# A change to a kernel

A Trainium2 kernel in Tile. Each change is traced through the code before it is run; then its result is given, and at the end why.

## The inputs

From the reference program:

~~~python
kernel_name = 'mk_conv_attn_hybrid_d2_conv_nchw384_d136e6'
~~~

The reference program's inputs, by name, type and shape:

~~~text
x: float32 [4, 384, 32, 32]
L0_conv_x_proj_weight: float32 [4, 44, 384]
L0_conv_dt_projs_weight: float32 [4, 384, 12]
L0_conv_dt_projs_bias: float32 [4, 384]
L0_conv_A_logs: float32 [1536, 16]
L0_conv_Ds: float32 [1536]
L0_conv_ln_weight: float32 [384]
L0_conv_ln_bias: float32 [384]
L1_attn_Wq: float32 [384, 384]
L1_attn_Wk: float32 [384, 384]
L1_attn_Wv: float32 [384, 384]
L1_ffn_gate_w: float32 [384, 4]
L1_ffn_gate_b: float32 [4]
L1_ffn_w1: float32 [4, 384, 1536]
L1_ffn_b1: float32 [4, 1536]
L1_ffn_w2: float32 [4, 1536, 384]
L1_ffn_b2: float32 [4, 384]
~~~

## The kernel

This version passes the check below.

~~~python
from contextlib import ExitStack
import concourse.bass as bass
import concourse.tile as tile
from concourse import mybir
from concourse.masks import make_identity
from concourse._compat import with_exitstack
F32 = mybir.dt.float32
AF = mybir.ActivationFunctionType
ALU = mybir.AluOpType
AX = mybir.AxisListType
PSUM = bass.MemoryType.PSUM
DRAM = bass.MemoryType.DRAM
P = 128
B = 4
C = 384
M = C // P
HW = 32
L = HW * HW
NH = L // 512
K = 4
N = 16
R = 12
E = 4
HID = 4 * C
NF = HID // P
BC0 = 32
XD = BC0 + 2 * N
NEG = -1.0e30
DJ = 32
NI = P // DJ
NQ = N // NI
NJ = P // DJ
NG = C // DJ
PAIRS = ((0, 2), (1, 3))
@with_exitstack
def hybrid_kernel(
    ctx: ExitStack,
    tc: tile.TileContext,
    x: bass.AP,
    w_x: bass.AP,
    w_dt: bass.AP,
    dt_bias: bass.AP,
    a_logs: bass.AP,
    d_skip: bass.AP,
    ln_w: bass.AP,
    ln_b: bass.AP,
    wq: bass.AP,
    wk: bass.AP,
    wv: bass.AP,
    gate_w: bass.AP,
    gate_b: bass.AP,
    w1: bass.AP,
    b1: bass.AP,
    w2: bass.AP,
    b2: bass.AP,
    group: bass.AP,
    out: bass.AP,
):
    nc = tc.nc
    const = ctx.enter_context(tc.tile_pool(name="const", bufs=1))
    dram = ctx.enter_context(tc.tile_pool(name="dram", bufs=1, space=DRAM))
    ident = const.tile([P, P], F32, tag="ident", name="ident")
    make_identity(nc, ident)
    mean_w = const.tile([P, P], F32, tag="mean_w", name="mean_w")
    nc.vector.memset(mean_w, 1.0 / C)
    eps = const.tile([P, 1], F32, tag="eps", name="eps")
    nc.vector.memset(eps, 1e-5)
    x1 = [dram.tile([P, M, L], F32, tag=f"x1_{b}", name=f"x1_{b}") for b in range(B)]
    def layernorm(psum, tmp, dst, src, name):
        mu = psum.tile([P, 512], F32, tag="pm", name=f"mu_{name}")
        for c in range(M):
            nc.tensor.matmul(mu, mean_w, src[:, c, :], start=(c == 0), stop=(c == M - 1))
        nc.vector.tensor_tensor(
            dst, src, mu.unsqueeze(1).to_broadcast([P, M, 512]), ALU.subtract
        )
        sq = tmp.tile([P, M, 512], F32, tag="ln_sq", name=f"sq_{name}")
        nc.scalar.activation(sq, dst, AF.Square)
        var = psum.tile([P, 512], F32, tag="pm", name=f"var_{name}")
        for c in range(M):
            nc.tensor.matmul(var, mean_w, sq[:, c, :], start=(c == 0), stop=(c == M - 1))
        rstd = tmp.tile([P, 512], F32, tag="ln_rstd", name=f"rstd_{name}")
        nc.scalar.activation(rstd, var, AF.Sqrt, bias=eps)
        nc.vector.reciprocal(rstd, rstd)
        nc.vector.tensor_tensor(
            dst, dst, rstd.unsqueeze(1).to_broadcast([P, M, 512]), ALU.mult
        )
    with ExitStack() as ph:
        wts = ph.enter_context(tc.tile_pool(name="s_w", bufs=1))
        one = ph.enter_context(tc.tile_pool(name="s_one", bufs=1))
        two = ph.enter_context(tc.tile_pool(name="s_two", bufs=2))
        bcp = ph.enter_context(tc.tile_pool(name="s_bc", bufs=3))
        dtp = ph.enter_context(tc.tile_pool(name="s_dt", bufs=6))
        hp = ph.enter_context(tc.tile_pool(name="s_h", bufs=4))
        scr = ph.enter_context(tc.tile_pool(name="s_scr", bufs=4, space=DRAM))
        ps_y = ph.enter_context(tc.tile_pool(name="s_psy", bufs=1, space=PSUM))
        ps_b = ph.enter_context(tc.tile_pool(name="s_psb", bufs=2, space=PSUM))
        ps_m = ph.enter_context(tc.tile_pool(name="s_psm", bufs=2, space=PSUM))
        def load_x(b):
            xn = one.tile([P, M, L], F32, tag="xn", name=f"xn_{b}")
            nc.sync.dma_start(xn, x[b].rearrange("(m p) l -> p m l", p=P))
            return xn
        first_x = load_x(0)
        grp = wts.tile([P, M, C], F32, tag="grp", name="grp")
        nc.scalar.dma_start(grp, group.rearrange("(c p) d -> p c d", p=P))
        wx = wts.tile([P, M, K, XD], F32, tag="wx", name="wx")
        nc.scalar.dma_start(wx, w_x.rearrange("(c p) k j -> p c k j", p=P))
        wdt = wts.tile([R, K, C], F32, tag="wdt", name="wdt")
        nc.scalar.dma_start(wdt, w_dt)
        dtb = wts.tile([P, K, M], F32, tag="dtb", name="dtb")
        nc.scalar.dma_start(dtb, dt_bias)
        lnw = wts.tile([P, M], F32, tag="lnw", name="lnw")
        nc.scalar.dma_start(lnw, ln_w)
        lnb = wts.tile([P, M], F32, tag="lnb", name="lnb")
        nc.scalar.dma_start(lnb, ln_b)
        dsk = wts.tile([P, M, K], F32, tag="dsk", name="dsk")
        nc.scalar.dma_start(dsk, d_skip)
        dsum = wts.tile([P, M], F32, tag="dsum", name="dsum")
        nc.vector.tensor_reduce(dsum, dsk, AX.X, ALU.add)
        a_raw = wts.tile([P, K * NG, N], F32, tag="a_raw", name="a_raw")
        for i in range(NI):
            nc.scalar.dma_start(
                a_raw[i * DJ : (i + 1) * DJ], a_logs.rearrange("(g d) n -> d g n", d=DJ)
            )
        a4 = wts.tile([P, K * NG, NQ], F32, tag="a4", name="a4")
        for i in range(NI):
            s = slice(i * DJ, (i + 1) * DJ)
            nc.vector.tensor_copy(
                a4[s], a_raw[s].rearrange("p g (q i) -> p g q i", i=NI)[:, :, :, i]
            )
        nc.scalar.activation(a4, a4, AF.Exp)
        nc.vector.tensor_scalar_mul(a4, a4, -1.0)
        sel = wts.tile([P, DJ], F32, tag="sel", name="sel")
        nc.vector.tensor_reduce(sel, ident.rearrange("p (i d) -> p d i", d=DJ), AX.X, ALU.add)
        def groupnorm(b, xn):
            st = two.tile([P, M, NH, 6], F32, tag="gn_st", name=f"gn_st_{b}")
            mv = two.tile([P, M, 2], F32, tag="gn_mv", name=f"gn_mv_{b}")
            for m in range(M):
                for h in range(NH):
                    nc.vector.bn_stats(st[:, m, h, :], xn[:, m, h * 512 : (h + 1) * 512])
                nc.vector.bn_aggr(mv[:, m, :], st[:, m].rearrange("p h s -> p (h s)"))
            def over_group(v, name):
                ps = ps_m.tile([P, 512], F32, tag="pm", name=f"gn_{name}_{b}")
                for m in range(M):
                    for c in range(M):
                        nc.tensor.matmul(
                            ps[:, m : m + 1],
                            grp[:, c, m * P : (m + 1) * P],
                            v[:, c : c + 1],
                            start=(c == 0),
                            stop=(c == M - 1),
                        )
                return ps[:, :M]
            mean_c = two.tile([P, M], F32, tag="gn_mc", name=f"gn_mc_{b}")
            nc.vector.tensor_copy(mean_c, mv[:, :, 0])
            mean = two.tile([P, M], F32, tag="gn_mean", name=f"gn_mean_{b}")
            nc.vector.tensor_copy(mean, over_group(mean_c, "mean"))
            dev = two.tile([P, M], F32, tag="gn_dev", name=f"gn_dev_{b}")
            nc.vector.tensor_sub(dev, mean_c, mean)
            nc.vector.tensor_mul(dev, dev, dev)
            nc.vector.tensor_add(dev, dev, mv[:, :, 1])
            rstd = two.tile([P, M], F32, tag="gn_rstd", name=f"gn_rstd_{b}")
            nc.scalar.activation(rstd, over_group(dev, "var"), AF.Sqrt, bias=eps)
            nc.vector.reciprocal(rstd, rstd)
            xt = one.tile([P, M, L], F32, tag="xt", name=f"xt_{b}")
            for m in range(M):
                nc.vector.tensor_scalar(
                    xn[:, m, :], xn[:, m, :], mean[:, m : m + 1], rstd[:, m : m + 1],
                    ALU.subtract, ALU.mult,
                )
                nc.scalar.copy(
                    xt[:, m, :].rearrange("p (w h) -> p w h", h=HW),
                    xn[:, m, :].rearrange("p (h w) -> p w h", w=HW),
                )
            return xt
        pend = {}
        def project_x(b, k):
            u = state[b][0] if k % 2 == 0 else state[b][1]
            xd = two.tile([XD, L], F32, tag=f"xd{k // 2}", name=f"xd_{b}_{k}")
            for h in range(NH):
                s = bass.ts(h, 512)
                ps = ps_m.tile([P, 512], F32, tag="pm", name=f"pxd_{b}_{k}_{h}")
                for c in range(M):
                    nc.tensor.matmul(
                        ps[:XD, :], wx[:, c, k, :], u[:, c, s], start=(c == 0), stop=(c == M - 1)
                    )
                nc.scalar.copy(xd[:, s], ps[:XD, :])
            rows = scr.tile([2, N, L], F32, tag="rows", name=f"rows_{b}_{k}")
            nc.sync.dma_start(rows.rearrange("j n l -> (j n) l"), xd[BC0:XD, :])
            dts = scr.tile([2, C, L], F32, tag="dts", name=f"dts_{b}_{k}")
            pend[b, k] = (u, xd, rows, dts)
        def project_dt(b, k, m):
            u, xd, rows, dts = pend[b, k]
            dt = two.tile([P, 2, L], F32, tag="dt", name=f"dt_{b}_{k}_{m}")
            for h in range(NH):
                s = bass.ts(h, 512)
                ps = ps_m.tile([P, 512], F32, tag="pm", name=f"pdt_{b}_{k}_{m}_{h}")
                nc.tensor.matmul(
                    ps, wdt[:, k, m * P : (m + 1) * P], xd[:R, s], start=True, stop=True
                )
                nc.scalar.activation(dt[:, 0, s], ps, AF.Softplus, bias=dtb[:, k, m : m + 1])
            nc.vector.tensor_mul(dt[:, 1, :], dt[:, 0, :], u[:, m, :])
            nc.scalar.dma_start(
                dts[:, m * P : (m + 1) * P, :].rearrange("j p l -> p j l"), dt
            )
        def spread_dt(b, k, g):
            dts = pend[b, k][3]
            out_ = []
            for j, tag in enumerate(("dt4", "du4")):
                t = dtp.tile([P, L], F32, tag=tag, name=f"{tag}_{b}_{k}_{g}")
                src = dts[j, g * DJ : (g + 1) * DJ, :]
                src = bass.AP(tensor=src.tensor, offset=src.offset, ap=[[0, NI], *src.ap])
                nc.sync.dma_start(t, src)
                out_.append(t)
            return out_
        def spread_bc(b, k, m, q):
            rows = pend[b, k][2]
            bc = bcp.tile([P, 2, L], F32, tag="bc", name=f"bc_{b}_{k}_{m}_{q}")
            for j in range(2):
                src = rows[j, q * NI : (q + 1) * NI, :]
                src = bass.AP(
                    tensor=src.tensor, offset=src.offset, ap=[src.ap[0], [0, DJ], src.ap[1]]
                )
                nc.sync.dma_start(bc[:, j, :], src)
            return bc
        def unit(b, k, m, q, j, dt4, du4, bc, y, first, last):
            g = m * NJ + j
            step = -1 if k >= 2 else 1
            name = f"{b}_{k}_{g}_{q}"
            da = two.tile([P, L], F32, tag="da", name=f"da_{name}")
            nc.scalar.activation(da, dt4, AF.Exp, scale=a4[:, k * NG + g, q : q + 1])
            v = ps_b.tile([P, L], F32, tag="v", name=f"v_{name}")
            nc.vector.tensor_tensor(v, du4, bc[:, 0, :], ALU.mult)
            h = hp.tile([P, L], F32, tag="h", name=f"h_{name}")
            nc.vector.tensor_tensor_scan(
                h[:, ::step], da[:, ::step], v[:, ::step], 0.0, op0=ALU.mult, op1=ALU.add
            )
            nc.gpsimd.tensor_tensor(h, h, bc[:, 1, :], ALU.mult)
            for half in range(NH):
                s = bass.ts(half, 512)
                nc.tensor.matmul(
                    y[j * DJ : (j + 1) * DJ, s], sel, h[:, s], start=first, stop=last,
                    tile_position=(0, j * DJ),
                )
        state = {}
        def ready_image(b):
            xn = first_x if b == 0 else load_x(b)
            state[b] = (xn, groupnorm(b, xn))
        def finish(b, yb, xr):
            for h in range(NH):
                s = bass.ts(h, 512)
                layernorm(ps_m, one, yb[:, :, s], yb[:, :, s], f"l0_{b}_{h}")
            for m in range(M):
                nc.scalar.activation(
                    yb[:, m, :], yb[:, m, :], AF.Gelu,
                    bias=lnb[:, m : m + 1], scale=lnw[:, m : m + 1],
                )
                nc.vector.tensor_add(xr[:, m, :], xr[:, m, :], yb[:, m, :])
            nc.scalar.dma_start(x1[b], xr)
        def preparation(b, pair):
            todo = []
            if pair == 0:
                todo.append(lambda: ready_image(b))
            ks = PAIRS[pair]
            for k in ks:
                todo.append(lambda k=k: project_x(b, k))
            for m in range(M):
                for k in ks:
                    todo.append(lambda k=k, m=m: project_dt(b, k, m))
            return todo
        stages = [(b, pair) for b in range(B) for pair in range(2)]
        todo = []
        for f in preparation(*stages[0]):
            f()
        yb = {}
        xr = {}
        for si, (b, pair) in enumerate(stages):
            if si + 1 < len(stages):
                todo.extend(preparation(*stages[si + 1]))
            count = 0
            for m in range(M):
                y = ps_y.tile([P, L], F32, tag="y", name=f"y_{b}_{pair}_{m}")
                for k in PAIRS[pair]:
                    dt4 = [spread_dt(b, k, m * NJ + j) for j in range(NJ)]
                    for q in range(NQ):
                        bc = spread_bc(b, k, m, q)
                        for j in range(NJ):
                            unit(
                                b, k, m, q, j, *dt4[j], bc, y,
                                k == PAIRS[pair][0] and q == 0, k == PAIRS[pair][1] and q == NQ - 1,
                            )
                            count += 1
                            if count % 8 == 4 and todo:
                                todo.pop(0)()
                if pair == 0:
                    if m == 0:
                        yb[b] = one.tile([P, M, L], F32, tag="yb", name=f"yb_{b}")
                        xr[b] = one.tile([P, M, L], F32, tag="xr", name=f"xr_{b}")
                        nc.scalar.dma_start(xr[b], x[b].rearrange("(m p) l -> p m l", p=P))
                    nc.vector.scalar_tensor_tensor(
                        yb[b][:, m, :], state[b][0][:, m, :], dsum[:, m : m + 1], y,
                        ALU.mult, ALU.add,
                    )
                else:
                    v = yb[b][:, m, :].rearrange("p (h w) -> p h w", w=HW)
                    nc.vector.tensor_tensor(
                        v, v, y.rearrange("p (w h) -> p h w", h=HW), ALU.add
                    )
            if pair == 1:
                todo.insert(0, lambda b=b: finish(b, yb[b], xr[b]))
        for f in todo:
            f()
    keep = ctx.enter_context(tc.tile_pool(name="keep", bufs=1))
    t2 = keep.tile([P, M, B * L], F32, tag="t2", name="t2")
    with ExitStack() as ph:
        wts = ph.enter_context(tc.tile_pool(name="a_w", bufs=1))
        one = ph.enter_context(tc.tile_pool(name="a_one", bufs=1))
        two = ph.enter_context(tc.tile_pool(name="a_two", bufs=2))
        small = ph.enter_context(tc.tile_pool(name="a_small", bufs=4))
        ps_m = ph.enter_context(tc.tile_pool(name="a_psm", bufs=2, space=PSUM))
        ps_s = ph.enter_context(tc.tile_pool(name="a_pss", bufs=2, space=PSUM))
        ps_t = ph.enter_context(tc.tile_pool(name="a_pst", bufs=1, space=PSUM))
        ps_o = ph.enter_context(tc.tile_pool(name="a_pso", bufs=1, space=PSUM))
        wqkv = wts.tile([P, 3, M, C], F32, tag="wqkv", name="wqkv")
        for j, src in enumerate((wq, wk, wv)):
            nc.scalar.dma_start(wqkv[:, j], src.rearrange("(c p) d -> p c d", p=P))
        causal = wts.tile([P, P], F32, tag="causal", name="causal")
        nc.gpsimd.memset(causal, 0.0)
        nc.gpsimd.affine_select(
            out=causal, in_=causal, compare_op=ALU.is_ge, fill=NEG, base=0,
            pattern=[[-1, P]], channel_multiplier=1,
        )
        scale = float(C) ** -0.5
        def load_t(b):
            xb = two.tile([P, M, L], F32, tag="xb", name=f"xb_{b}")
            nc.sync.dma_start(xb, x1[b])
            return xb
        nxt = load_t(0)
        for b in range(B):
            xb = nxt
            if b + 1 < B:
                nxt = load_t(b + 1)
            xn = one.tile([P, M, L], F32, tag="axn", name=f"axn_{b}")
            for h in range(NH):
                s = bass.ts(h, 512)
                layernorm(ps_m, two, xn[:, :, s], xb[:, :, s], f"at_{b}_{h}")
            qt = one.tile([P, M, L], F32, tag="qt", name=f"qt_{b}")
            kt = one.tile([P, M, L], F32, tag="kt", name=f"kt_{b}")
            for j, dst in ((0, qt), (1, kt)):
                for m in range(M):
                    for h in range(NH):
                        s = bass.ts(h, 512)
                        ps = ps_m.tile([P, 512], F32, tag="pm", name=f"pqk_{b}_{j}_{m}_{h}")
                        for c in range(M):
                            nc.tensor.matmul(
                                ps, wqkv[:, j, c, m * P : (m + 1) * P], xn[:, c, s],
                                start=(c == 0), stop=(c == M - 1),
                            )
                        if j == 0:
                            nc.scalar.copy(dst[:, m, s], ps)
                        else:
                            nc.vector.tensor_copy(dst[:, m, s], ps)
            vt = one.tile([P, L // P, C], F32, tag="vt", name=f"vt_{b}")
            for i in range(L // P):
                ps = ps_m.tile([P, 512], F32, tag="pm", name=f"pv_{b}_{i}")
                for c in range(M):
                    nc.tensor.matmul(
                        ps[:, :C], xn[:, c, i * P : (i + 1) * P], wqkv[:, 2, c, :],
                        start=(c == 0), stop=(c == M - 1),
                    )
                nc.vector.tensor_copy(vt[:, i, :], ps[:, :C])
            for h in range(NH):
                pt = two.tile([P, L // P, 512], F32, tag="pt", name=f"pt_{b}_{h}")
                for q in range(4):
                    i = 4 * h + q
                    wd = (i + 1) * P
                    ss = ps_s.tile([P, L], F32, tag="ss", name=f"ss_{b}_{i}")
                    for o in range(0, wd, 512):
                        e = min(wd, o + 512)
                        for c in range(M):
                            nc.tensor.matmul(
                                ss[:, o:e], qt[:, c, i * P : (i + 1) * P], kt[:, c, o:e],
                                start=(c == 0), stop=(c == M - 1),
                            )
                    nc.vector.tensor_add(ss[:, i * P : wd], ss[:, i * P : wd], causal)
                    nb = small.tile([P, 1], F32, tag="nb", name=f"nb_{b}_{i}")
                    nc.vector.tensor_reduce(nb, ss[:, :wd], AX.X, ALU.max)
                    nc.vector.tensor_scalar_mul(nb, nb, -scale)
                    pr = two.tile([P, L], F32, tag="pr", name=f"pr_{b}_{i}")
                    rs = small.tile([P, 1], F32, tag="rs", name=f"rs_{b}_{i}")
                    nc.scalar.activation(
                        pr[:, :wd], ss[:, :wd], AF.Exp, bias=nb, scale=scale, accum_out=rs
                    )
                    nc.vector.reciprocal(rs, rs)
                    nc.vector.tensor_scalar_mul(pr[:, :wd], pr[:, :wd], rs)
                    for j0 in range(0, i + 1, 4):
                        nj = min(4, i + 1 - j0)
                        tp = ps_t.tile([P, 4, P], F32, tag="tp", name=f"tp_{b}_{i}_{j0}")
                        for j in range(nj):
                            nc.tensor.transpose(
                                tp[:, j, :], pr[:, (j0 + j) * P : (j0 + j + 1) * P], ident
                            )
                        nc.any.tensor_copy(
                            pt[:, j0 : j0 + nj, q * P : (q + 1) * P], tp[:, :nj, :]
                        )
                nj = 4 * h + 4
                for m in range(M):
                    po = ps_o.tile([P, 512], F32, tag="po", name=f"po_{b}_{h}_{m}")
                    for j in range(nj):
                        o = max(0, j - 4 * h) * P
                        nc.tensor.matmul(
                            po[:, o:], vt[:, j, m * P : (m + 1) * P], pt[:, j, o:],
                            start=(j == 0), stop=(j == nj - 1),
                        )
                    nc.vector.tensor_add(
                        t2[:, m, b * L + h * 512 : b * L + (h + 1) * 512],
                        xb[:, m, h * 512 : (h + 1) * 512], po,
                    )
    with ExitStack() as ph:
        one = ph.enter_context(tc.tile_pool(name="f_one", bufs=1))
        two = ph.enter_context(tc.tile_pool(name="f_two", bufs=2))
        wp = ph.enter_context(tc.tile_pool(name="f_w", bufs=2))
        hid = ph.enter_context(tc.tile_pool(name="f_h", bufs=4))
        ps_m = ph.enter_context(tc.tile_pool(name="f_psm", bufs=1, space=PSUM))
        ps_h = ph.enter_context(tc.tile_pool(name="f_psh", bufs=3, space=PSUM))
        ps_o = ph.enter_context(tc.tile_pool(name="f_pso", bufs=4, space=PSUM))
        gw = one.tile([P, M, E], F32, tag="gw", name="gw")
        nc.scalar.dma_start(gw, gate_w.rearrange("(c p) e -> p c e", p=P))
        gb = one.tile([P, E], F32, tag="gb", name="gb")
        nc.scalar.dma_start(gb, gate_b.partition_broadcast(P))
        b1s = one.tile([P, E, NF], F32, tag="b1s", name="b1s")
        nc.scalar.dma_start(b1s, b1)
        b2s = one.tile([P, E, M], F32, tag="b2s", name="b2s")
        nc.scalar.dma_start(b2s, b2)
        def load_expert(e):
            w1s = wp.tile([P, M, HID], F32, tag="w1s", name=f"w1s_{e}")
            nc.sync.dma_start(w1s, w1[e].rearrange("(c p) f -> p c f", p=P))
            w2s = wp.tile([P, NF, C], F32, tag="w2s", name=f"w2s_{e}")
            nc.sync.dma_start(w2s, w2[e].rearrange("(f p) d -> p f d", p=P))
            return w1s, w2s
        weights = {0: load_expert(0), 1: load_expert(1)}
        NT = B * L
        NC = NT // 512
        NTT = NT // P
        xn = one.tile([P, M, NT], F32, tag="fxn", name="fxn")
        sc = one.tile([P, NTT, E], F32, tag="sc", name="sc")
        for h in range(NC):
            s = bass.ts(h, 512)
            layernorm(ps_m, two, xn[:, :, s], t2[:, :, s], f"ff_{h}")
            pg = ps_h.tile([P, 512], F32, tag="ph", name=f"pg_{h}")
            for q in range(4):
                i = 4 * h + q
                for c in range(M):
                    nc.tensor.matmul(
                        pg[:, q * E : (q + 1) * E], xn[:, c, i * P : (i + 1) * P], gw[:, c, :],
                        start=(c == 0), stop=(c == M - 1),
                    )
            nc.vector.tensor_tensor(
                sc[:, 4 * h : 4 * h + 4, :],
                pg[:, : 4 * E].rearrange("p (q e) -> p q e", e=E),
                gb.unsqueeze(1).to_broadcast([P, 4, E]),
                ALU.add,
            )
        def spread(v):
            return v.unsqueeze(2).to_broadcast([P, NTT, E])
        red = one.tile([P, NTT], F32, tag="red", name="red")
        nc.vector.tensor_reduce(red, sc, AX.X, ALU.max)
        nc.vector.tensor_tensor(sc, sc, spread(red), ALU.subtract)
        nc.scalar.activation(sc, sc, AF.Exp)
        nc.vector.tensor_reduce(red, sc, AX.X, ALU.add)
        nc.vector.reciprocal(red, red)
        nc.vector.tensor_tensor(sc, sc, spread(red), ALU.mult)
        cnt = one.tile([P, NTT, E], F32, tag="cnt", name="cnt")
        cmp = one.tile([P, NTT, E], F32, tag="cmp", name="cmp")
        nc.vector.memset(cnt, 0.0)
        for d in range(E):
            other = sc[:, :, d : d + 1]
            if d > 0:
                nc.vector.tensor_tensor(
                    cmp[:, :, :d], other.to_broadcast([P, NTT, d]), sc[:, :, :d], ALU.is_gt
                )
                nc.vector.tensor_add(cnt[:, :, :d], cnt[:, :, :d], cmp[:, :, :d])
            if d < E - 1:
                nc.vector.tensor_tensor(
                    cmp[:, :, d + 1 :], other.to_broadcast([P, NTT, E - 1 - d]),
                    sc[:, :, d + 1 :], ALU.is_ge,
                )
                nc.vector.tensor_add(cnt[:, :, d + 1 :], cnt[:, :, d + 1 :], cmp[:, :, d + 1 :])
        mk = one.tile([P, NTT, E], F32, tag="mk", name="mk")
        nc.vector.scalar_tensor_tensor(mk, cnt, 1.5, sc, ALU.is_lt, ALU.mult)
        nc.vector.tensor_reduce(red, mk, AX.X, ALU.add)
        nc.vector.tensor_scalar_add(red, red, 1e-9)
        nc.vector.reciprocal(red, red)
        nc.vector.tensor_tensor(mk, mk, spread(red), ALU.mult)
        acc = {}
        def hidden(e, h, f):
            ph_ = ps_h.tile([P, 512], F32, tag="ph", name=f"ph_{e}_{h}_{f}")
            w1s = weights[e][0]
            for c in range(M):
                nc.tensor.matmul(
                    ph_, w1s[:, c, f * P : (f + 1) * P], xn[:, c, h * 512 : (h + 1) * 512],
                    start=(c == 0), stop=(c == M - 1),
                )
            ht = hid.tile([P, 512], F32, tag="ht", name=f"ht_{e}_{h}_{f}")
            nc.scalar.activation(ht, ph_, AF.Gelu, bias=b1s[:, e, f : f + 1])
            return ht
        def project(e, h, f, ht):
            w2s = weights[e][1]
            s = bass.ts(h, 512)
            if f == 0:
                acc["y"] = [
                    ps_o.tile([P, 512], F32, tag="po", name=f"fy_{e}_{h}_{m}") for m in range(M)
                ]
                pw = ps_m.tile([P, 512], F32, tag="pm", name=f"pw_{e}_{h}")
                for q in range(4):
                    nc.tensor.matmul(
                        pw[:, q * P : (q + 1) * P],
                        mk[:, 4 * h + q, e : e + 1].to_broadcast([P, P]), ident,
                        start=True, stop=True,
                    )
                acc["w"] = two.tile([P, 512], F32, tag="tw", name=f"tw_{e}_{h}")
                nc.vector.tensor_copy(acc["w"], pw)
            for m in range(M):
                nc.tensor.matmul(
                    acc["y"][m], w2s[:, f, m * P : (m + 1) * P], ht,
                    start=(f == 0), stop=(f == NF - 1),
                )
            if f == NF - 1:
                for m in range(M):
                    tmp = two.tile([P, 512], F32, tag="fo", name=f"fo_{e}_{h}_{m}")
                    nc.vector.scalar_tensor_tensor(
                        tmp, acc["y"][m], b2s[:, e, m : m + 1], acc["w"], ALU.add, ALU.mult
                    )
                    nc.gpsimd.tensor_tensor(t2[:, m, s], t2[:, m, s], tmp, ALU.add)
                if e == E - 1:
                    b, o = h // NH, (h % NH) * 512
                    nc.sync.dma_start(
                        out[b, :, o : o + 512].rearrange("(m p) l -> p m l", p=P), t2[:, :, s]
                    )
                if h == NC - 1 and e + 2 < E:
                    weights[e + 2] = load_expert(e + 2)
        pending = None
        for e in range(E):
            for h in range(NC):
                for f in range(NF):
                    ht = hidden(e, h, f)
                    if pending is not None:
                        project(*pending)
                    pending = (e, h, f, ht)
        project(*pending)
def kernel(**inputs):
    import numpy as np
    import concourse.bacc as bacc
    from concourse.bass_utils import run_bass_kernel_spmd
    g = {n: np.asarray(v) for n, v in inputs.items()}
    f32 = np.float32
    def tiled(v):
        v = v.reshape(*v.shape[:-1], -1, P)
        return np.moveaxis(v, -1, 0)
    wx = np.zeros((C, K, XD), f32)
    proj = np.transpose(g["L0_conv_x_proj_weight"], (2, 0, 1))
    wx[:, :, :R] = proj[:, :, :R]
    wx[:, :, BC0:] = proj[:, :, R:]
    channel = np.arange(C) // (C // 32)
    group = np.where(channel[:, None] == channel[None, :], f32(32.0 / C), f32(0.0)).astype(f32)
    arrays = {
        "x": g["x"].reshape(B, C, L),
        "w_x": wx,
        "w_dt": np.transpose(g["L0_conv_dt_projs_weight"], (2, 0, 1)),
        "dt_bias": tiled(g["L0_conv_dt_projs_bias"]),
        "a_logs": g["L0_conv_A_logs"],
        "d_skip": np.transpose(tiled(g["L0_conv_Ds"].reshape(K, C)), (0, 2, 1)),
        "ln_w": tiled(g["L0_conv_ln_weight"]),
        "ln_b": tiled(g["L0_conv_ln_bias"]),
        "wq": g["L1_attn_Wq"],
        "wk": g["L1_attn_Wk"],
        "wv": g["L1_attn_Wv"],
        "gate_w": g["L1_ffn_gate_w"],
        "gate_b": g["L1_ffn_gate_b"],
        "w1": g["L1_ffn_w1"],
        "b1": tiled(g["L1_ffn_b1"]),
        "w2": g["L1_ffn_w2"],
        "b2": tiled(g["L1_ffn_b2"]),
        "group": group,
    }
    nc = bacc.Bacc("TRN2", target_bir_lowering=False, num_devices=1)
    in_map, args = {}, []
    for name, a in arrays.items():
        a = np.ascontiguousarray(a)
        in_map[f"in_{name}"] = a
        args.append(
            nc.dram_tensor(f"in_{name}", a.shape, mybir.dt.from_np(a.dtype), kind="ExternalInput").ap()
        )
    args.append(nc.dram_tensor("out_0", (B, C, L), F32, kind="ExternalOutput").ap())
    with tile.TileContext(nc) as tc:
        hybrid_kernel(tc, *args)
    r = run_bass_kernel_spmd(nc, [in_map], core_ids=[0])
    return r.results[0]["out_0"].reshape(B, C, HW, HW)
~~~

## The check

Each version is built for the chip and then run in the instruction-level simulator with its race detector on. The run must end, and the outputs must be finite and agree with the reference within bounds. A version can fail by a data race, a semaphore race, a deadlock, NaN or inf, wrong values, a read of memory that it has not written, or a refusal by the build. The simulator fills memory that was never written with NaN and refuses most reads of bytes that still belong to an earlier tile. Tile gives a tile its slot at its first write; tiles of one tag take their slots in the order in which the code first writes them, while other ready work may be reordered; a deadlock over slots is found when the kernel is built.

## Change 1, to the kernel above

~~~diff
--- before.py
+++ after.py
@@ -91,6 +91,7 @@
         bcp = ph.enter_context(tc.tile_pool(name="s_bc", bufs=3))
         dtp = ph.enter_context(tc.tile_pool(name="s_dt", bufs=6))
         hp = ph.enter_context(tc.tile_pool(name="s_h", bufs=4))
+        dap = ph.enter_context(tc.tile_pool(name="s_da", bufs=3))
         scr = ph.enter_context(tc.tile_pool(name="s_scr", bufs=4, space=DRAM))
         ps_y = ph.enter_context(tc.tile_pool(name="s_psy", bufs=1, space=PSUM))
         ps_b = ph.enter_context(tc.tile_pool(name="s_psb", bufs=2, space=PSUM))
@@ -116,21 +117,24 @@
         nc.scalar.dma_start(dsk, d_skip)
         dsum = wts.tile([P, M], F32, tag="dsum", name="dsum")
         nc.vector.tensor_reduce(dsum, dsk, AX.X, ALU.add)
-        a_raw = wts.tile([P, K * NG, N], F32, tag="a_raw", name="a_raw")
+        a_raw = one.tile([P, K * NG, N], F32, tag="xt", name="a_raw")
         for i in range(NI):
-            nc.scalar.dma_start(
-                a_raw[i * DJ : (i + 1) * DJ], a_logs.rearrange("(g d) n -> d g n", d=DJ)
+            nc.scalar.dma_start(a_raw[i::NI], a_logs.rearrange("(g d) n -> d g n", d=DJ))
+        nc.scalar.activation(a_raw, a_raw, AF.Exp)
+        state_i = wts.tile([P, NI], F32, tag="state_i", name="state_i")
+        nc.vector.tensor_reduce(
+            state_i, ident.rearrange("p (d i) -> p i d", i=NI), AX.X, ALU.add
+        )
+        nc.vector.tensor_scalar_mul(state_i, state_i, -1.0)
+        a4 = wts.tile([P, K * NG, NQ], F32, tag="a4", name="a4")
+        nc.vector.memset(a4, 0.0)
+        for i in range(NI):
+            nc.vector.scalar_tensor_tensor(
+                a4, a_raw.rearrange("p g (q i) -> p g q i", i=NI)[:, :, :, i],
+                state_i[:, i : i + 1], a4, ALU.mult, ALU.add,
             )
-        a4 = wts.tile([P, K * NG, NQ], F32, tag="a4", name="a4")
-        for i in range(NI):
-            s = slice(i * DJ, (i + 1) * DJ)
-            nc.vector.tensor_copy(
-                a4[s], a_raw[s].rearrange("p g (q i) -> p g q i", i=NI)[:, :, :, i]
-            )
-        nc.scalar.activation(a4, a4, AF.Exp)
-        nc.vector.tensor_scalar_mul(a4, a4, -1.0)
         sel = wts.tile([P, DJ], F32, tag="sel", name="sel")
-        nc.vector.tensor_reduce(sel, ident.rearrange("p (i d) -> p d i", d=DJ), AX.X, ALU.add)
+        nc.vector.tensor_reduce(sel, ident.rearrange("p (d i) -> p d i", i=NI), AX.X, ALU.add)
         def groupnorm(b, xn):
             st = two.tile([P, M, NH, 6], F32, tag="gn_st", name=f"gn_st_{b}")
             mv = two.tile([P, M, 2], F32, tag="gn_mv", name=f"gn_mv_{b}")
@@ -208,7 +212,7 @@
             for j, tag in enumerate(("dt4", "du4")):
                 t = dtp.tile([P, L], F32, tag=tag, name=f"{tag}_{b}_{k}_{g}")
                 src = dts[j, g * DJ : (g + 1) * DJ, :]
-                src = bass.AP(tensor=src.tensor, offset=src.offset, ap=[[0, NI], *src.ap])
+                src = bass.AP(tensor=src.tensor, offset=src.offset, ap=[src.ap[0], [0, NI], src.ap[1]])
                 nc.sync.dma_start(t, src)
                 out_.append(t)
             return out_
@@ -217,30 +221,49 @@
             bc = bcp.tile([P, 2, L], F32, tag="bc", name=f"bc_{b}_{k}_{m}_{q}")
             for j in range(2):
                 src = rows[j, q * NI : (q + 1) * NI, :]
-                src = bass.AP(
-                    tensor=src.tensor, offset=src.offset, ap=[src.ap[0], [0, DJ], src.ap[1]]
-                )
+                src = bass.AP(tensor=src.tensor, offset=src.offset, ap=[[0, DJ], *src.ap])
                 nc.sync.dma_start(bc[:, j, :], src)
             return bc
-        def unit(b, k, m, q, j, dt4, du4, bc, y, first, last):
+        def front(t):
+            b, k, m, q, j = t["at"]
             g = m * NJ + j
-            step = -1 if k >= 2 else 1
-            name = f"{b}_{k}_{g}_{q}"
-            da = two.tile([P, L], F32, tag="da", name=f"da_{name}")
-            nc.scalar.activation(da, dt4, AF.Exp, scale=a4[:, k * NG + g, q : q + 1])
-            v = ps_b.tile([P, L], F32, tag="v", name=f"v_{name}")
-            nc.vector.tensor_tensor(v, du4, bc[:, 0, :], ALU.mult)
-            h = hp.tile([P, L], F32, tag="h", name=f"h_{name}")
+            name = t["name"] = f"{b}_{k}_{g}_{q}"
+            t["da"] = dap.tile([P, L], F32, tag="da", name=f"da_{name}")
+            nc.scalar.activation(t["da"], t["dt4"], AF.Exp, scale=a4[:, k * NG + g, q : q + 1])
+            t["v"] = ps_b.tile([P, L], F32, tag="v", name=f"v_{name}")
+            return nc.vector.tensor_tensor(t["v"], t["du4"], t["bc"][:, 0, :], ALU.mult)
+        def middle(t):
+            step = -1 if t["at"][1] >= 2 else 1
+            t["h"] = hp.tile([P, L], F32, tag="h", name=f"h_{t['name']}")
             nc.vector.tensor_tensor_scan(
-                h[:, ::step], da[:, ::step], v[:, ::step], 0.0, op0=ALU.mult, op1=ALU.add
+                t["h"][:, ::step], t["da"][:, ::step], t["v"][:, ::step], 0.0,
+                op0=ALU.mult, op1=ALU.add,
             )
-            nc.gpsimd.tensor_tensor(h, h, bc[:, 1, :], ALU.mult)
+        def back(t, after):
+            h, j = t["h"], t["at"][4]
+            product = nc.gpsimd.tensor_tensor(h, h, t["bc"][:, 1, :], ALU.mult)
+            if after is not None:
+                tc.add_manual_dep(
+                    product.ins, after.ins.name,
+                    mybir.DependencyInfo(mybir.DependencyClass.Sync, mybir.DependencyReason.DATA),
+                    reason="beside a scan",
+                )
             for half in range(NH):
                 s = bass.ts(half, 512)
                 nc.tensor.matmul(
-                    y[j * DJ : (j + 1) * DJ, s], sel, h[:, s], start=first, stop=last,
-                    tile_position=(0, j * DJ),
-                )
+                    t["y"][j * DJ : (j + 1) * DJ, s], sel, h[:, s],
+                    start=t["first"], stop=t["last"], tile_position=(0, j * DJ),
+                )
+            if t["then"] is not None:
+                t["then"]()
+        flow = []
+        def push(t):
+            flow.append(t)
+            done = front(t) if t is not None else None
+            if len(flow) > 2 and flow[-3] is not None:
+                back(flow[-3], done)
+            if len(flow) > 1 and flow[-2] is not None:
+                middle(flow[-2])
         state = {}
         def ready_image(b):
             xn = first_x if b == 0 else load_x(b)
@@ -277,6 +300,20 @@
             if si + 1 < len(stages):
                 todo.extend(preparation(*stages[si + 1]))
             count = 0
+            def evict(b=b, pair=pair, m=0, y=None):
+                if pair == 0:
+                    nc.vector.scalar_tensor_tensor(
+                        yb[b][:, m, :], state[b][0][:, m, :], dsum[:, m : m + 1], y,
+                        ALU.mult, ALU.add,
+                    )
+                    return
+                v = yb[b][:, m, :].rearrange("p (h w) -> p h w", w=HW)
+                nc.vector.tensor_tensor(v, v, y.rearrange("p (w h) -> p h w", h=HW), ALU.add)
+                if m == M - 1:
+                    todo.insert(0, lambda: finish(b, yb[b], xr[b]))
+            if pair == 0:
+                yb[b] = one.tile([P, M, L], F32, tag="yb", name=f"yb_{b}")
+                xr[b] = one.tile([P, M, L], F32, tag="xr", name=f"xr_{b}")
             for m in range(M):
                 y = ps_y.tile([P, L], F32, tag="y", name=f"y_{b}_{pair}_{m}")
                 for k in PAIRS[pair]:
@@ -284,29 +321,20 @@
                     for q in range(NQ):
                         bc = spread_bc(b, k, m, q)
                         for j in range(NJ):
-                            unit(
-                                b, k, m, q, j, *dt4[j], bc, y,
-                                k == PAIRS[pair][0] and q == 0, k == PAIRS[pair][1] and q == NQ - 1,
-                            )
+                            last = k == PAIRS[pair][1] and q == NQ - 1
+                            push(dict(
+                                at=(b, k, m, q, j), dt4=dt4[j][0], du4=dt4[j][1], bc=bc, y=y,
+                                first=k == PAIRS[pair][0] and q == 0, last=last,
+                                then=(lambda m=m, y=y: evict(m=m, y=y))
+                                if last and j == NJ - 1 else None,
+                            ))
                             count += 1
                             if count % 8 == 4 and todo:
                                 todo.pop(0)()
-                if pair == 0:
-                    if m == 0:
-                        yb[b] = one.tile([P, M, L], F32, tag="yb", name=f"yb_{b}")
-                        xr[b] = one.tile([P, M, L], F32, tag="xr", name=f"xr_{b}")
-                        nc.scalar.dma_start(xr[b], x[b].rearrange("(m p) l -> p m l", p=P))
-                    nc.vector.scalar_tensor_tensor(
-                        yb[b][:, m, :], state[b][0][:, m, :], dsum[:, m : m + 1], y,
-                        ALU.mult, ALU.add,
-                    )
-                else:
-                    v = yb[b][:, m, :].rearrange("p (h w) -> p h w", w=HW)
-                    nc.vector.tensor_tensor(
-                        v, v, y.rearrange("p (w h) -> p h w", h=HW), ALU.add
-                    )
-            if pair == 1:
-                todo.insert(0, lambda b=b: finish(b, yb[b], xr[b]))
+            if pair == 0:
+                nc.scalar.dma_start(xr[b], x[b].rearrange("(m p) l -> p m l", p=P))
+        push(None)
+        push(None)
         for f in todo:
             f()
     keep = ctx.enter_context(tc.tile_pool(name="keep", bufs=1))
~~~

### Trace

1. The diff, hunk by hunk.
   - Hunk 1 adds SBUF pool `s_da` (3 slots), which replaces tag `da` in `two`.
   - Hunk 2 moves `a_raw` to tag `xt` of `one`, with partitions `i::NI`. It adds `state_i` [P,4] and builds `a4` by masked sums. `sel` groups `(d i)`.
   - Hunk 3 makes the `dt4`/`du4` source d outer, i inner.
   - Hunk 4 makes the `bc` source d outer. It splits `unit` into `front`, `middle` and `back`, adds a manual dependency, and adds `flow`/`push`.
   - Hunk 5 adds `evict` and moves the `yb[b]`, `xr[b]` tile() calls to the stage start.
   - Hunk 6 attaches a `then` callback to each last unit, moves the `xr` load after the m loop, and drains with two `push(None)`.

2. SBUF space. Bytes per partition:
   - const is about 1056.
   - `s_w` holds 4608+3072+6144+768+128 = 14720, plus about 256 for small tiles.
   - `s_one` holds 4·12288+6144+2048 = 57344.
   - `s_two` holds 2·(4096+4096+8192) = 32768, plus about 640.
   - `s_bc` is 24576, `s_dt` 49152, `s_h` 16384 and `s_da` 12288.
   - The sum is 209184. The Trainium skill's SBUF page leaves about 208 KiB, or 212992, so it fits by about 3.7 KiB.
   - PSUM is 2+4+2 = 8 banks, as before.

3. Does the new partition layout agree everywhere?
   - `a_raw[i::NI]` has 32 partitions 4d+i, and the source is [32,48,16], so the shapes match. The step is in dim 0 of a DMA.
   - For p=4d+i, `state_i[p,i]` is -1 and the other three entries are 0. Hence `a4[p,g,q] = -exp(A[32g+d, 4q+i])`.
   - `dt4` uses `[[L,32],[0,4],[1,L]]`, so p=4d+i holds channel d. `bc` uses `[[0,32],[L,4],[1,L]]`, so p holds state 4q+i.
   - `sel[p,d]` is 1 where p//4 = d.
   - All five agree. `a4` is zeroed by `nc.vector.memset(a4, 0.0)` before it is read, and every operand of the vector instructions that build `a4` starts at partition 0.

4. Does `a_raw` collide with `xt_0`? Its last reader is the fourth `scalar_tensor_tensor`, written before `groupnorm` writes `xt_0` for the first time. The slot passes in that order, and nothing before that release needs `xt_0`.

5. Can the pipeline run out of slots? Push n runs front(n), back(n-2), middle(n-1).
   - `v_n` takes the slot of `v_{n-2}`, whose scan was written in push n-1, so two slots suffice.
   - At front(n), `da_{n-1}` and `da_n` are live, against three slots.
   - `h` has two live, against four slots.
   - `bc` 0 is last read in the back of unit 3, at push 5. Its slot is next wanted by the fourth `bc`, at unit 12.
   - `dt4`/`du4` are read only in `front`. All 16 fronts of a (m,k) group precede the next group's spreads, so the six slots turn over.
   - No cycle appears.

6. Manual dependency: `product.ins` is joined to `after.ins.name`, product n-2 with front multiply n. front(n) needs only scan n-2 for its slot, and product n-2 needs scan n-2. Either direction of the edge is acyclic. The drain passes `None`, which the `if` skips.

7. Is the single `y` slot kept in order across m? Take m=0 to m=1 in stage 0. Unit 31 is the last of m=0 and has `then`. Push 33 runs back(31), its two matmuls and then the callback. Push 34 runs back(32), the first matmul of the new `y`. The old `y` is read before the new one is written. `start` is set once per j, each j in its own quadrant, with one bank per half.

8. Which `evict` does that callback call? The lambda is `lambda m=m, y=y: evict(m=m, y=y)`. It freezes `m` and `y` as defaults, but `evict` is a free name looked up at call time in `hybrid_kernel`. The defaults `b=b, pair=pair` are bound on the function object made at each stage start. For m=0 and m=1 the callback runs inside its own stage, so the object is the right one.

9. The last m of a stage. Stage 0 is (b=0, pair=0) with 96 units, 0 to 95.
   - Unit 95 carries the callback for m=2. Push 95 runs only its front.
   - Stage 1 starts before any further push, and `def evict(b=b, pair=pair, ...)` rebinds the name with b=0, pair=1.
   - Push 96 runs middle(95). Push 97 runs back(95), and `t["then"]()` reaches the new `evict` with b=0, pair=1, m=2.
   - The branch `if pair == 0` is not taken. The code runs `v = yb[b][:, m, :]...` and `nc.vector.tensor_tensor(v, v, y..., ALU.add)`.

10. Who has written `yb[0][:, 2, :]` by then? Stage 0's callbacks wrote `[:, 0, :]` and `[:, 1, :]` only. The write of `[:, 2, :]` was the pair-0 branch that was skipped. Tag `yb` has one slot, and `yb_0` is its first tile. No instruction ahead of this add writes those 4096 bytes per partition, so the add reads memory never written. No scheduling can supply a missing write.

11. Consequences. The same call has `m == M - 1`, so `finish(0, ...)` is inserted and popped at count 4 of stage 1. It normalizes the unwritten third chunk and stores `x1[0]` before pair 1 has been added. After stage 1, the m=2 callback resolves to b=1, pair=0 and writes image 0's `y` into `yb[1]`. The name `yb[1]` and `state[1]` exist by then: `ready_image(1)` is popped at count 12 of stage 1. No Python error or slot cycle comes ahead of the bad read. Stage 7 alone drains with its own `evict`.

12. The layout rewrite, slots, space and dependency edge close. The certain fault is the late-bound `evict`: at the first stage boundary the vector add reads `yb_0[:, 2, :]`, which nothing has written. In the simulator those bytes are NaN, so NaN is how the same fault would show if the read itself were not named. Wrong sums for later images rank behind it. The forecast is a failure by a read of unwritten memory.

Verdict before the run: it reads memory that it has not written, or goes out of bounds (chance of passing: 2 in 100).

### Result

The version read memory that it had not written, or went out of bounds.

~~~text
RuntimeError: Attempt to read data for sbuf tensor yb_0_271 (id: 37) accessed memory that's uninitialized
~~~

## Trying a fix

Steps 8 to 10 found this fault: the message's `yb_0_271` is tile `yb_0`, whose third chunk stage 1's rebound `evict` reads unwritten. The number 271 and `id: 37` name the tensor, not an offset. Each callback has to carry its own stage's function.

~~~diff
--- before.py
+++ after.py
@@ -326,5 +326,5 @@
                                 at=(b, k, m, q, j), dt4=dt4[j][0], du4=dt4[j][1], bc=bc, y=y,
                                 first=k == PAIRS[pair][0] and q == 0, last=last,
-                                then=(lambda m=m, y=y: evict(m=m, y=y))
+                                then=(lambda m=m, y=y, evict=evict: evict(m=m, y=y))
                                 if last and j == NJ - 1 else None,
                             ))
~~~

Unit 95's callback now runs the pair-0 branch at push 97, before `ready_image(1)` is popped at count 4 of stage 1. `finish(0)` enters `todo` in stage 2's third push and is popped at count 4, before `yb_1` is first written. Space and slots stay as they were. A race or wrong values in code after the old failure remain the risk, which looks small. Chance of passing: 90 in 100.

The patched version passed the check.

The pass confirms that the late lookup of `evict` was the fault; the patched version was not run on a chip. The patch cures it: each callback keeps its stage's function, with no order added and nothing of the change given up. One count in the forecast is off: it puts `finish(0)` in "stage 2's third push", but unit 191 reaches `back` at push 193, the second. No other place needs mending. The manual dependency was not tested alone.

## Why change 1 failed

Python's name lookup decides this case, and it is visible in the code: a lambda's defaults are frozen when it is made, its free names looked up when it is called. Before the change the eviction ran inline at the end of each m, with the loop's own `pair`.

A chip would be harmed too, though this was not run there: the add would use leftover SBUF bytes, and later boundaries would send results to the wrong branch or image.

The trace in hindsight. The forecast before the run was right. Steps 9 and 10 decided it and hold. Recounted: 32 units per m and 96 per stage; the SBUF sum of 209184 bytes leaves about 3,600 of about 212,800. The pass of the patched version, which differs only in the binding of `evict`, settles for the check that the partition layout, the shared `xt` slot, the space and the manual dependency hold together. The direction of that dependency was left open in step 6, which weighed both.

To carry over. When eviction or another epilogue becomes a callback run by a software pipeline, check each free name in it at the first call after a loop boundary: if the callback can run after a function is redefined for the next stage, bind that function, or the stage's values that it takes, when the callback is made, as its data are.
